# A change to a kernel

A Trainium2 kernel in Tile. Each change is traced through the code before it is run; then its result is given, and at the end why.

## The inputs

From the reference program:

~~~python
kernel_name = 'mk_seq_preln_d1_jaxref_r8_7dd5a8'
~~~

The reference program's inputs, by name, type and shape:

~~~text
L0_attn_x: float32 [8, 512, 128]
L0_attn_A: float32 [128, 128]
L0_attn_B: float32 [128, 128]
L0_attn_C: float32 [128, 128]
L0_attn_gamma: float32 [128]
L0_attn_beta: float32 [128]
L0_ffn_Wqkv: float32 [6, 128, 3072]
L0_ffn_q_scale: float32 [6, 64]
L0_ffn_k_scale: float32 [6, 64]
L0_ffn_Wo: float32 [6, 1024, 128]
L0_ffn_ln_g: float32 [6, 128]
L0_ffn_ln_b: float32 [6, 128]
L0_ffn_W1: float32 [6, 128, 682]
L0_ffn_b1: float32 [6, 682]
L0_ffn_W2: float32 [6, 341, 128]
L0_ffn_b2: float32 [6, 128]
~~~

## The kernel

This version passes the check below. Parts that the changes do not touch are left out, as marked.

~~~python
from contextlib import ExitStack
import concourse.bass as bass
import concourse.tile as tile
from concourse import mybir
from concourse._compat import with_exitstack
F32 = mybir.dt.float32
BF16 = mybir.dt.bfloat16
AF = mybir.ActivationFunctionType
ALU = mybir.AluOpType
AX = mybir.AxisListType
PSUM = bass.MemoryType.PSUM
B, S, D = 8, 512, 128
P = 128
DEPTH = 6
HEADS = 16
DH = 64
WINDOW = 32
INNER = HEADS * DH
DI = 341
KC = [(0, 128), (128, 128), (256, 85)]
EPS = 1e-5
QK_SCALE = 8.0
NEG = -1.0e30
NPAIR = HEADS // 2
GP = 4
NG = NPAIR // GP
QB = 32
KB = QB + WINDOW
NT = S // P
NBLK = S // QB
BT = P // QB
VW = DH + 1
QU = DH // 2
NU = 4
# ... lines 35 to 40 stand in the diff
    ctx: ExitStack,
    tc: tile.TileContext,
    x: bass.AP,
    abc_t: bass.AP,
    gamma: bass.AP,
    beta: bass.AP,
# ... lines 47 to 57 left out
):
    nc = tc.nc
    const = ctx.enter_context(tc.tile_pool(name="const", bufs=1))
    state = ctx.enter_context(tc.tile_pool(name="state", bufs=1))
    wpool = ctx.enter_context(tc.tile_pool(name="weights", bufs=1))
    ident = const.tile([P, P], F32, name="ident")
    nc.sync.dma_start(ident, eye)
    dram = ctx.enter_context(
# ... lines 66 to 83 stand in the diff
    nc.scalar.dma_start(rope_sb, rope)
    mask_sb = const.tile([P, 2, GP, KB], BF16, name="mask_sb")
    nc.scalar.dma_start(mask_sb, mask)
    ident_b = const.tile([P, P], BF16, name="ident_b")
    nc.vector.tensor_copy(ident_b, ident)
# ... lines 89 to 104 stand in the diff
    sel_sb = const.tile([P, QU], F32, name="sel_sb")
# ... lines 106 to 113 stand in the diff
    nc.vector.memset(ones_d, 1.0 / D)
    xT = state.tile([P, B, S], F32, name="xT")
    def load_qk(l, g):
        w = wpool.tile([P, NU, 2, P], F32, tag=f"wqk{g}", name=f"wqk{l}_{g}")
        c = g * NU * 2 * P
        nc.sync.dma_start(
            w.rearrange("p u h c -> p (u h c)"), w_qkv[l, :, c : c + NU * 2 * P]
# ... lines 121 to 131 left out
    def load_ffn_weights(l):
        w1 = wpool.tile([P, 2 * DI], F32, tag="w1", name=f"w1_{l}")
        nc.sync.dma_start(w1, w_1[l])
        w2 = wpool.tile([P, 3, D], F32, tag="w2", name=f"w2_{l}")
        nc.sync.dma_start(
            w2[:, :2, :], w_2[l, : 2 * P, :].rearrange("(c p) d -> p c d", p=P)
# ... lines 138 to 260 stand in the diff
                for t in range(NT):
# ... lines 262 to 267 stand in the diff
                    for i in "xay"
                )
                if inside:
                    self.y = nt[:, :, :, 4:8]
                nc.vector.tensor_scalar(self.x, nt[:, :, :, :4], floor, None, op)
            def solve(self):
# ... lines 274 to 277 left out
                for k in range(3):
                    nc.vector.scalar_tensor_tensor(a, x, -0.5, y, ALU.mult, ALU.mult)
                    nc.vector.tensor_mul(a, a, y)
                    nc.vector.scalar_tensor_tensor(
                        y if k < 2 else rk[:, :, :, :4], a, 1.5, y, ALU.add, ALU.mult
                    )
        def norms_by_row(nm):
            kt = mm(f"kt_{nm}")
            for t in range(NT):
                nc.tensor.transpose(
                    kt[:, t * P : (t + 1) * P],
# ... lines 289 to 304 stand in the diff
                sq = tmp.tile([P, 2, S], F32, tag="sq", name=f"sq_{nm}", bufs=4)
                t = tmp.tile([P, 2, S], F32, tag="t", name=f"t_{nm}", bufs=4)
                raw = mm(f"rawa_{nm}")
# ... lines 308 to 322 stand in the diff
                nm = f"{self.nm}_{c}"
                raw = mm(f"rawb_{nm}")
# ... lines 325 to 339 stand in the diff
                for half in range(2):
                    for c in range(NU):
                        nc.tensor.matmul(
                            nsq[c * QU : (c + 1) * QU, :],
                            sel_sb,
                            self.sqs[c][:, half, :],
                            start=(half == 0),
# ... lines 347 to 382 stand in the diff
                for j in range(2):
                    k0 = (4 * k + 2 * j + 1) * QB
                    for par in range(2):
                        nc.tensor.matmul(
                            ps[par * KB : (par + 1) * KB, j],
                            self.xs[:, k0 : k0 + KB],
                            self.wv[:, par * GP * DH : (par + 1) * GP * DH],
                            start=True,
# ... lines 391 to 396 stand in the diff
                )
            def between(self, m):
                w = 8 * m
                up = min(w + 9, NBLK)
                for r0 in range(0, P, KB):
                    lo, hi = slice(r0, r0 + QB), slice(r0 + QB, r0 + KB)
                    nc.sync.dma_start(
                        self.v[hi, w : w + 7 : 2], self.v[lo, w + 1 : w + 8 : 2]
                    )
                    nc.sync.dma_start(
                        self.v[lo, w + 2 : up : 2], self.v[hi, w + 1 : up - 1 : 2]
                    )
            def mask(self, t):
                sct = scp.tile([P, 2, S], F32, tag="sc", name=f"sc_{self.nm}_{t}")
                self.sc = sct[:, :, : GP * KB].rearrange("p a (i k) -> p a i k", k=KB)
                for blk in range(2):
                    for par in range(2):
                        rows = slice(par * DH, (par + 1) * DH)
# ... lines 415 to 421 stand in the diff
                        )
            def scores(self, t, pairs):
                for i in pairs:
                    for blk in range(BT):
# ... lines 426 to 439 stand in the diff
                nc.vector.reduce_max(mx, self.sc, AX.X)
                self.e = ep.tile([P, GP, 2, KB], F32, tag="e", name=f"e_{nm}")
                nc.vector.tensor_sub(
                    self.e.rearrange("p i a k -> p a i k"),
                    self.sc,
                    mx.unsqueeze(3).to_broadcast([P, 2, GP, KB]),
                )
            def exps(self):
                nc.scalar.activation(self.e, self.e, AF.Exp, scale=QK_SCALE)
            def turn(self, t):
                nm = f"{self.nm}_{t}"
                tp = accp.tile([P, GP, P], F32, tag="acc", name=f"tp_{nm}")
                for i in range(GP):
# ... lines 453 to 458 stand in the diff
                if pairs[0] == 0:
                    self.avs = [
                        accp.tile(
                            [P, GP, P], F32, tag="acc", name=f"av_{self.nm}_{t}_{par}"
# ... lines 463 to 465 left out
                for i in pairs:
                    for blk in range(BT):
                        for par, av in enumerate(self.avs):
                            rows = slice(par * KB, (par + 1) * KB)
                            nc.tensor.matmul(
                                av[blk * QB : (blk + 1) * QB, i, :VW],
                                self.eT[rows, i, blk * QB : (blk + 1) * QB],
                                self.v[rows, BT * t + blk, i, :],
                                start=True,
# ... lines 475 to 480 stand in the diff
                    [P, GP, 2, DH], F32, tag="ao", name=f"ao_{nm}", bufs=2
                )
                for par, av in enumerate(self.avs):
                    rc = small.tile([P, GP], F32, tag="rc", name=f"rc_{nm}_{par}")
                    nc.vector.reciprocal(rc, av[:, :, DH])
                    nc.vector.tensor_mul(
                        self.ao[t][:, :, par, :],
                        av[:, :, :DH],
                        rc.unsqueeze(2).to_broadcast([P, GP, DH]),
                    )
            def turn_back(self, t):
                if t == 0:
                    self.aoT = aop.tile([P, GP, S], F32, tag="ao", name=f"aoT_{self.nm}")
                at = accp.tile([P, GP, P], F32, tag="acc", name=f"at_{self.nm}_{t}")
                for i in range(GP):
# ... lines 496 to 501 stand in the diff
                for c in range(GP):
                    nc.tensor.matmul(
                        self.yp,
                        wo[:, self.g * GP + c, :],
                        self.aoT[:, c, :],
# ... lines 507 to 514 stand in the diff
                self.w1, self.w2 = ws
            def pair(self, tag, bufs, nm, j):
                return tmp.tile(
                    [P, 2, S], F32, tag=tag, name=f"{nm}_{self.nm}_{j}", bufs=bufs
                )
            def shift(self):
                self.ctr = []
                for j in range(0, GP, 2):
                    xs = self.pair("xf", 2, "xf", j)
                    b = self.b0 + j
                    nc.vector.memset(xs[D // 2 :, :, 0:1], 0.0)
                    nc.sync.dma_start(xs[: D // 2], xT[: D // 2, b : b + 2, :])
                    nc.sync.dma_start(
                        xs[D // 2 :, :, 1:], xT[D // 2 :, b : b + 2, : S - 1]
                    )
                    self.ctr += [xs[:, i, :] for i in range(2)]
# ... lines 531 to 554 left out
            def biases(self):
                bp = mm(f"bp_{self.nm}")
                for h in range(2):
                    for k, (k0, kn) in enumerate(KC):
                        nc.tensor.matmul(
                            bp[:kn, 3 * h + k : 3 * h + k + 1],
                            self.w1[:, h * DI + k0 : h * DI + k0 + kn],
                            par_sb[:, self.l, 5:6],
                            start=True,
                            stop=True,
                            skip_group_check=True,
                        )
                self.b1 = small.tile([P, 6], F32, tag="b1", name=f"b1_{self.nm}", bufs=1)
                nc.vector.tensor_copy(self.b1, par_sb[:, self.l, 7:13])
                for h in range(2):
                    for k, (k0, kn) in enumerate(KC):
                        c = slice(3 * h + k, 3 * h + k + 1)
                        nc.vector.tensor_add(self.b1[:kn, c], bp[:kn, c], self.b1[:kn, c])
# ... lines 573 to 614 left out
                gl = tmp.tile([P, S], F32, tag="bs", name=f"gl_{nm}")
# ... lines 616 to 624 left out
            def output(self, j, prs):
                b = self.b0 + j
                yp = accp.tile([P, S], F32, tag="acc", name=f"yf_{self.nm}_{j}")
                for k, (k0, kn) in enumerate(KC):
                    nc.tensor.matmul(
                        yp,
                        self.w2[:kn, k, :],
                        prs[j, k - k % 2][:kn, k % 2, :],
                        start=(k == 0),
                        stop=(k == len(KC) - 1),
                    )
                nc.vector.scalar_tensor_tensor(
                    xT[:, b, :],
                    yp,
                    par_sb[:, self.l, 6:7],
                    xT[:, b, :],
# ... lines 641 to 658 stand in the diff
            if n + 2 < len(todo):
                if t == 1 or n + 2 not in groups:
                    begin(n + 2)
                two = groups.get(n + 2)
            last, lt = (cur, t - 1) if t > 0 else (old, NT - 1)
            back, bt = (cur, t - 2) if t > 1 else (old, NT - 2 + t)
            fill = [[] for _ in range(5)]
            if one and t == 0:
                fill[0] = [one.sums]
                fill[1] = [one.norms, lambda: one.values(0), lambda: one.inv.solve()]
                fill[2] = [lambda: one.values(1), lambda: one.between(0)]
                fill[3] = [lambda: one.values(2)]
            if feed and t == 0:
                fill[4] = fill[2] + fill[3]
                fill[2] = [lambda: feed.centre((0, 1))]
# ... lines 674 to 680 stand in the diff
            if old and t == 1:
                fill[3] = [lambda: old.project(wo)]
            if two and t >= 2:
                u = 2 * t - 4
                fill[0] = [lambda: two.unit_a(u)]
                fill[1] = [lambda: two.unit_b(u)]
                fill[2] = [lambda: two.unit_a(u + 1)]
                fill[3] = [lambda: two.unit_b(u + 1)]
            if one and t == 3:
                fill[4] = [lambda: one.values(3), lambda: one.between(1)]
            if feed and t == 1:
                fill[4] = [feed.norms_back]
            if feed and t == 2:
                fill[4] = fill[2] + fill[3]
                fill[3] = fill[1]
                fill[2] = fill[0]
# ... lines 697 to 705 stand in the diff
            if cur:
                cur.mask(t)
                cur.scores(t, (0, 1))
            run(1)
            if cur:
                cur.scores(t, (2, 3))
# ... lines 712 to 714 left out
                feed.apply()
            if cur:
                cur.less_max(t)
            if feed and t == 1:
# ... lines 719 to 727 stand in the diff
                one.finish(1)
                if not feed:
                    one.finish(2)
                    one.finish(3)
# ... lines 732 to 739 left out
            if old and t == 1:
                old.add()
            if one and t == 3 and renew(n + 1):
                l, _, g = todo[n + 1]
                wv[g] = load_v(l + 1, g)
# ... lines 745 to 772 stand in the diff
            feed.shift()
            feed.centre(range(GP))
            feed.sums()
            feed.norms()
# ... lines 777 to 779 left out
        for b in range(B):
            tp = mm(f"otp_{b}")
# ... lines 782 to 785 left out
            xr = tmp.tile([P, NT, D], F32, tag="sq", name=f"xr_{b}", bufs=4)
# ... lines 787 to 790 left out
def _constants():
# ... lines 792 to 794 left out
    half = np.arange(0, DH, 2, dtype=f)
# ... lines 796 to 800 left out
    scale = base[None, :] ** power[:, None]
# ... lines 802 to 804 left out
    rope = np.stack([np.stack([np.tile(a.T, (4, 1)) for a in t], 1) for t in tabs], 1)
    rope = rope.astype(f)
# ... lines 807 to 809 left out
    first = band & ((r >= QB) | (c >= WINDOW))
# ... lines 811 to 831 left out
    qk = w[:, :, : 2 * INNER].reshape(DEPTH, D, 2, NG, 2, 4, 2, QU)
    qk = qk.transpose(0, 1, 3, 2, 4, 6, 5, 7).reshape(DEPTH, D, 2 * INNER)
# ... lines 834 to 836 left out
    b1 = col(i["L0_ffn_b1"])
    for base in (0, DI):
        for k0, kn in KC:
# ... lines 840 to 871 left out
~~~

## The check

Each version is built for the chip and then run in the instruction-level simulator with its race detector on. The run must end, and the outputs must be finite and agree with the reference within bounds. A version can fail by a data race, a semaphore race, a deadlock, NaN or inf, wrong values, a read of memory that it has not written, or a refusal by the build. The simulator fills memory that was never written with NaN and refuses most reads of bytes that still belong to an earlier tile. Tile gives a tile its slot at its first write; tiles of one tag take their slots in the order in which the code first writes them, while other ready work may be reordered; a deadlock over slots is found when the kernel is built. The race detector takes semaphore waits and drains, with what follows from them, as order. Queue order serves between TensorE's matmuls and transposes, except in the row-tile case below; on another engine it does not order a compute instruction's write after an earlier compute instruction's read, whatever the distance. It also counts as data races, when nothing orders them, two engines on one PSUM bank and 32-partition quadrant, reads included; two matmuls from different row tiles of one tiling mode into one bank and quadrant; and two Pool instructions in which different Q7 cores both read or both write the same 16 partitions, the cores being counted from each operand's start partition. A wait on an engine's compute instruction covers its earlier compute instructions. Most reads of SBUF or PSUM bytes last written under another tensor's name are refused, padding included.

## Change 1, to the kernel above

~~~diff
--- before.py
+++ after.py
@@ -35,6 +35,8 @@
 RSQRT_SEED = float(0x5F3759DF)
 I32 = mybir.dt.int32
 TB = 64
+PACE = 0.35
+KT = WINDOW + P
 PL = 13
 @with_exitstack
 def mk_seq_preln_kernel(
@@ -66,18 +68,10 @@
         tc.tile_pool(name="dram", bufs=1, space=bass.MemoryType.DRAM)
     )
     x1_d = dram.tile([P, NT, B, D], F32, name="x1_d")
-    s1x = tc.tile_pool(name="s1x", bufs=1)
-    s1p = s1x.__enter__()
-    x1 = s1p.tile([P, NT, B, D], F32, name="x1")
-    for c in range(S // P):
-        nc.sync.dma_start(
-            x1[:, c], x[:, c * P : (c + 1) * P, :].rearrange("b p d -> p b d")
-        )
-    abc = s1p.tile([P, 3, P], F32, name="abc")
-    nc.sync.dma_start(abc, abc_t)
-    gb = s1p.tile([P, 2, D], F32, name="gb")
-    nc.scalar.dma_start(gb[:, 0, :], gamma.partition_broadcast(P))
-    nc.scalar.dma_start(gb[:, 1, :], beta.partition_broadcast(P))
+    xn_d = dram.tile([P, NT, B, D], F32, name="xn_d")
+    xnT_d = dram.tile([P, NT, P, B], F32, name="xnT_d")
+    kh_d = dram.tile([4, P, GP, NT, WINDOW], F32, name="kh_d")
+    vh_d = dram.tile([4, 2, QB, NT, GP, VW], F32, name="vh_d")
     par_sb = const.tile([P, DEPTH, PL], F32, name="par_sb")
     nc.scalar.dma_start(par_sb, params)
     rope_sb = const.tile([P, 2, 3, S], F32, name="rope_sb")
@@ -89,16 +83,16 @@
     vbufs = []
     for i in range(2):
         vb = const.tile([P, NBLK, GP, VW], F32, name=f"vbuf{i}")
-        nc.gpsimd.memset(vb[:, 0], 0.0)
+        nc.gpsimd.memset(vb, 0.0)
         nc.gpsimd.memset(vb[:, :, :, DH:], 1.0)
         vbufs.append(vb)
     xbufs, kbufs = [], []
     for i in range(2):
         xb_ = const.tile([P, WINDOW + S], F32, name=f"xbuf{i}")
-        nc.gpsimd.memset(xb_[:, : WINDOW + 1], 0.0)
+        nc.gpsimd.memset(xb_, 0.0)
         xbufs.append(xb_)
-        kb_ = const.tile([P, GP, WINDOW + S], F32, name=f"kbuf{i}")
-        nc.gpsimd.memset(kb_[:, :, :WINDOW], 0.0)
+        kb_ = const.tile([P, GP, NT, KT], F32, name=f"kbuf{i}")
+        nc.gpsimd.memset(kb_[:, :, :, :WINDOW], 0.0)
         kbufs.append(kb_)
     rk = const.tile([P, NT, NU, QU], F32, name="rk")
     nc.gpsimd.memset(rk, 0.0)
@@ -106,8 +100,6 @@
     nc.scalar.dma_start(sel_sb, sel)
     selt_sb = const.tile([P, P], F32, name="selt_sb")
     nc.scalar.dma_start(selt_sb, sel_t)
-    epsb = const.tile([P, 1], F32, name="epsb")
-    nc.vector.memset(epsb, EPS)
     centre_sb = const.tile([P, P], F32, name="centre_sb")
     nc.vector.tensor_scalar_sub(centre_sb, ident, 1.0 / D)
     ones_d = const.tile([P, QU], F32, name="ones_d")
@@ -138,123 +130,216 @@
         )
         nc.sync.dma_start(w2[: DI - 2 * P, 2, :], w_2[l, 2 * P :, :])
         return w1, w2
+    s1w = wpool.tile([P, 2 * DI], F32, tag="w1", name="s1w")
+    abc = s1w[:, : 3 * P].rearrange("p (i c) -> p i c", i=3)
+    nc.sync.dma_start(abc, abc_t)
+    gb = s1w[:, 3 * P : 5 * P].rearrange("p (i c) -> p i c", i=2)
+    nc.scalar.dma_start(gb[:, 0, :], gamma.partition_broadcast(P))
+    nc.scalar.dma_start(gb[:, 1, :], beta.partition_broadcast(P))
     wqk = [load_qk(0, g) for g in range(NG)]
     wv = [load_v(0, g) for g in range(NG)]
     wo = load_wo(0)
-    ffn_w = load_ffn_weights(0)
-    with tc.tile_pool(name="s1", bufs=1) as s1, tc.tile_pool(
-        name="s1w", bufs=3
-    ) as s1w, tc.tile_pool(name="s1ps", bufs=2, space=PSUM) as s1ps:
-        def layernorm(dst, src, nm):
-            mv = s1w.tile([P, B, 2], F32, tag="mv", name=f"mv_{nm}")
-            for b in range(B):
-                st = s1w.tile([P, 6], F32, tag="st", name=f"st_{nm}_{b}", bufs=6)
-                nc.vector.bn_stats(st, src[:, b, :])
-                nc.vector.bn_aggr(mv[:, b, :], st)
-            sd = s1w.tile([P, B], F32, tag="sd", name=f"sd_{nm}")
-            nc.scalar.activation(sd, mv[:, :, 1], AF.Sqrt, bias=epsb)
-            rs = s1w.tile([P, B], F32, tag="rs", name=f"rs_{nm}")
-            nc.vector.reciprocal(rs, sd)
-            for b in range(B):
+    with tc.tile_pool(name="qk", bufs=2) as qkp, tc.tile_pool(
+        name="ao", bufs=1
+    ) as aop, tc.tile_pool(name="tmp", bufs=2) as tmp, tc.tile_pool(
+        name="e", bufs=1
+    ) as ep, tc.tile_pool(name="small", bufs=4) as small, tc.tile_pool(
+        name="rec", bufs=1
+    ) as recp, tc.tile_pool(name="acc", bufs=2, space=PSUM) as accp, tc.tile_pool(
+        name="sc", bufs=1, space=PSUM
+    ) as scp, ExitStack() as mms:
+        recs = ExitStack()
+        mmp = recs.enter_context(tc.tile_pool(name="mm3", bufs=3, space=PSUM))
+        xbp = recs.enter_context(tc.tile_pool(name="xb", bufs=1, space=PSUM))
+        def mm(nm):
+            return mmp.tile([P, S], F32, tag="mm", name=nm)
+        class Recurrence:
+            def __init__(self):
+                self.t, self.work, self.posted = 0, 0.0, 0
+                self.pieces, self.held = [], False
+                self.edge = recp.tile([P, B, NT], F32, name="edge")
+                self.hT = recp.tile([P, P, B], F32, name="hT")
+                self.xnT = {}
+            def load(self, c, src, nm, tag, bufs):
+                o = tmp.tile([P, B, D], F32, tag=tag, name=f"{nm}_{c}", bufs=bufs)
+                nc.sync.dma_start(o, src)
+                return o
+            def x_of(self, c):
+                return x[:, c * P : (c + 1) * P, :].rearrange("b p d -> p b d")
+            def stats(self, src, nm, bs=range(B)):
+                if bs[0] == 0:
+                    self.mv = small.tile([P, B, 2], F32, tag="mv", name=f"mv_{nm}", bufs=1)
+                mv = self.mv
+                for b in bs:
+                    st = small.tile([P, 6], F32, tag="st", name=f"st_{nm}_{b}", bufs=4)
+                    nc.vector.bn_stats(st, src[:, b, :])
+                    nc.vector.bn_aggr(mv[:, b, :], st)
+            def rsqrt(self, nm):
+                x_, y, a = (
+                    small.tile([P, B], F32, tag=f"r{i}", name=f"{i}_{nm}", bufs=1)
+                    for i in "xya"
+                )
+                nc.vector.tensor_scalar_add(x_, self.mv[:, :, 1], EPS)
                 nc.vector.tensor_scalar(
-                    dst[:, b, :],
-                    src[:, b, :],
-                    mv[:, b, 0:1],
-                    rs[:, b : b + 1],
-                    ALU.subtract,
-                    ALU.mult,
-                )
-        def to_feature_major(src, put, nm):
-            for q in range(B // 4):
-                tp = s1ps.tile([P, 4, P], F32, tag="tp", name=f"tp_{nm}_{q}")
+                    y.bitcast(I32), x_.bitcast(I32), -0.5, RSQRT_SEED, ALU.mult, ALU.add
+                )
+                for _ in range(3):
+                    nc.vector.scalar_tensor_tensor(a, x_, -0.5, y, ALU.mult, ALU.mult)
+                    nc.vector.tensor_mul(a, a, y)
+                    nc.vector.scalar_tensor_tensor(y, a, 1.5, y, ALU.add, ALU.mult)
+                self.rs = y
+            def normalise(self, dst, src, bs=range(B)):
+                for b in bs:
+                    nc.vector.tensor_scalar(
+                        dst[:, b, :],
+                        src[:, b, :],
+                        self.mv[:, b, 0:1],
+                        self.rs[:, b : b + 1],
+                        ALU.subtract,
+                        ALU.mult,
+                    )
+            def turned(self, src, nm, q):
+                tp = mm(f"rt_{nm}_{q}")
                 for j in range(4):
-                    nc.tensor.transpose(tp[:, j, :], src[:, 4 * q + j, :], ident)
-                put(q, tp)
-        xn = s1.tile([P, S // P, B, D], F32, name="xn")
-        xnT = s1.tile([P, S, B], F32, name="xnT")
-        hT = s1.tile([P, S, B], F32, name="hT")
-        for c in range(S // P):
-            layernorm(xn[:, c], x1[:, c], f"a{c}")
-            def put(q, tp, c=c):
-                nc.vector.tensor_copy(
-                    xnT[:, c * P : (c + 1) * P, 4 * q : 4 * q + 4].rearrange(
-                        "p t b -> p b t"
-                    ),
-                    tp,
-                )
-            to_feature_major(xn[:, c], put, f"a{c}")
-        def project(k):
-            xb = s1ps.tile([P, TB, B], F32, tag="xb", name=f"xb_{k}")
-            nc.tensor.matmul(
-                xb.rearrange("p t b -> p (t b)"),
-                abc[:, 1, :],
-                xnT[:, k * TB : (k + 1) * TB, :].rearrange("p t b -> p (t b)"),
-                start=True,
-                stop=True,
-            )
-            return xb
-        xb = project(0)
-        for k in range(S // TB):
-            nxt = project(k + 1) if k + 1 < S // TB else None
-            for tl in range(TB):
-                t = k * TB + tl
+                    nc.tensor.transpose(
+                        tp[:, j * P : (j + 1) * P], src[:, 4 * q + j, :], ident
+                    )
+                return tp.rearrange("p (b t) -> p b t", b=4)
+            def first(self, c):
+                nm = f"a{c}"
+                xc = self.load(c, self.x_of(c), "xc", "t", 4)
+                xn = tmp.tile([P, B, D], F32, tag="sq", name=f"xn_{c}", bufs=4)
+                if c:
+                    xnT = tmp.tile([P, P, B], F32, tag="u", name=f"xnT_{c}")
+                else:
+                    xnT = self.xnT[0] = recp.tile([P, P, B], F32, tag="xnT", name="xnT_0")
+                def a():
+                    self.stats(xc, nm)
+                def b():
+                    self.rsqrt(nm)
+                    self.normalise(xn, xc)
+                    nc.sync.dma_start(xn_d[:, c], xn)
+                def d():
+                    for q in range(B // 4):
+                        nc.vector.tensor_copy(
+                            xnT[:, :, 4 * q : 4 * q + 4].rearrange("p t b -> p b t"),
+                            self.turned(xn, nm, q),
+                        )
+                    if c:
+                        nc.sync.dma_start(xnT_d[:, c], xnT)
+                return [a, b, d]
+            def step(self):
+                t = self.t
+                c, tl = divmod(t, P)
+                k = tl % TB
+                if k == 0:
+                    self.xb = xbp.tile([P, TB, B], F32, tag="xb", name=f"xb_{t}")
+                    nc.tensor.matmul(
+                        self.xb.rearrange("p t b -> p (t b)"),
+                        abc[:, 1, :],
+                        self.xnT[c][:, tl : tl + TB, :].rearrange("p t b -> p (t b)"),
+                        start=True,
+                        stop=True,
+                    )
+                    if tl and c + 1 < NT:
+                        self.xnT[c + 1] = recp.tile(
+                            [P, P, B], F32, tag="xnT", name=f"xnT_{c + 1}"
+                        )
+                        nc.sync.dma_start(self.xnT[c + 1], xnT_d[:, c + 1])
                 if t > 0:
                     nc.tensor.matmul(
-                        xb[:, tl, :],
+                        self.xb[:, k, :],
                         abc[:, 0, :],
-                        hT[:, t - 1, :],
+                        self.hT[:, (t - 1) % P, :],
                         start=False,
                         stop=True,
                         skip_group_check=True,
                     )
-                nc.scalar.activation(hT[:, t, :], xb[:, tl, :], AF.Tanh)
-            xb = nxt
-        for c in range(S // P):
-            o = s1w.tile([P, B, D], F32, tag="o", name=f"o_{c}")
-            for q in range(B // 4):
-                yp = s1ps.tile([P, 4, D], F32, tag="yp", name=f"yp_{c}_{q}")
+                nc.scalar.activation(self.hT[:, tl, :], self.xb[:, k, :], AF.Tanh)
+                self.t, self.work = t + 1, 0.0
+                if tl == P - TB // 2:
+                    self.o = self.load(c, xn_d[:, c], "o", "xf", 2)
+                    self.x1 = self.load(c, self.x_of(c), "x1", "xf", 2)
+                if tl == P - 1:
+                    self.queue(c)
+                    self.held = True
+            def output(self, c, o, q):
+                yp = mm(f"yp_{c}_{q}")
                 for j in range(4):
                     nc.tensor.matmul(
-                        yp[:, j, :],
-                        hT[:, c * P : (c + 1) * P, 4 * q + j],
+                        yp[:, j * D : (j + 1) * D],
+                        self.hT[:, :, 4 * q + j],
                         abc[:, 2, :],
                         start=True,
                         stop=True,
-                    )
-                nc.vector.tensor_add(
-                    o[:, 4 * q : 4 * q + 4, :], yp, xn[:, c, 4 * q : 4 * q + 4, :]
-                )
-            layernorm(o, o, f"b{c}")
-            nc.gpsimd.tensor_mul(
-                o, o, gb[:, 0, :].unsqueeze(1).to_broadcast([P, B, D])
-            )
-            nc.gpsimd.tensor_add(
-                o, o, gb[:, 1, :].unsqueeze(1).to_broadcast([P, B, D])
-            )
-            nc.gpsimd.tensor_add(x1[:, c], x1[:, c], o)
-            nc.sync.dma_start(x1_d[:, c], x1[:, c])
-            x2 = s1w.tile([P, B, D], F32, tag="o", name=f"x2_{c}")
-            layernorm(x2, x1[:, c], f"c{c}")
-            def put2(q, tp, c=c):
-                nc.scalar.copy(xT[:, 4 * q : 4 * q + 4, c * P : (c + 1) * P], tp)
-            to_feature_major(x2, put2, f"c{c}")
-    s1x.__exit__(None, None, None)
-    with tc.tile_pool(name="qk", bufs=2) as qkp, tc.tile_pool(
-        name="ao", bufs=2
-    ) as aop, tc.tile_pool(name="tmp", bufs=2) as tmp, tc.tile_pool(
-        name="e", bufs=1
-    ) as ep, tc.tile_pool(name="small", bufs=4) as small, tc.tile_pool(
-        name="mm", bufs=4, space=PSUM
-    ) as mmp, tc.tile_pool(name="acc", bufs=2, space=PSUM) as accp, tc.tile_pool(
-        name="sc", bufs=1, space=PSUM
-    ) as scp:
-        def mm(nm):
-            return mmp.tile([P, S], F32, tag="mm", name=nm)
-        def shifted(b):
-            xs = xbufs[b % 2]
+                        skip_group_check=True,
+                    )
+                oq = o[:, 4 * q : 4 * q + 4, :]
+                nc.vector.tensor_add(oq, yp.rearrange("p (b d) -> p b d", b=4), oq)
+                if q:
+                    self.held = False
+            def queue(self, c):
+                o, x1 = self.o, self.x1
+                def scale(bs):
+                    g, b = (
+                        gb[:, i : i + 1, :].to_broadcast([P, B // 2, D]) for i in range(2)
+                    )
+                    nc.vector.tensor_mul(o[:, bs, :], o[:, bs, :], g)
+                    nc.vector.tensor_add(o[:, bs, :], o[:, bs, :], b)
+                def add():
+                    nc.vector.tensor_add(x1, x1, o)
+                    nc.sync.dma_start(x1_d[:, c], x1)
+                def turn(q):
+                    tp = self.turned(o, f"c{c}", q)
+                    sq = slice(4 * q, 4 * q + 4)
+                    nc.scalar.copy(xT[:, sq, c * P : (c + 1) * P], tp)
+                    nc.scalar.copy(self.edge[D // 2 :, sq, c], tp[D // 2 :, :, P - 1])
+                    if q:
+                        self.posted = c + 1
+                def norm(dst, src, nm):
+                    for b in range(0, B, 2):
+                        yield lambda b=b: self.stats(src, nm, (b, b + 1)), False
+                    yield lambda: self.rsqrt(nm), False
+                    for b in range(0, B, 4):
+                        yield lambda b=b: self.normalise(dst, src, range(b, b + 4)), False
+                self.pieces = [(lambda q=q: self.output(c, o, q), True) for q in range(2)]
+                self.pieces += norm(o, o, f"b{c}")
+                self.pieces += [(lambda: scale(slice(0, 4)), False)]
+                self.pieces += [(lambda: scale(slice(4, 8)), False), (add, False)]
+                self.pieces += norm(o, x1, f"c{c}")
+                self.pieces += [(lambda q=q: turn(q), True) for q in range(2)]
+            def piece(self, bank=True):
+                if self.pieces and (bank or not self.pieces[0][1]):
+                    self.pieces.pop(0)[0]()
+            def tick(self, us):
+                self.work += us
+                late = self.t % P == P - TB // 2 and self.pieces
+                if self.t < S and self.work >= PACE and not self.held and not late:
+                    self.step()
+            def need(self, c):
+                while self.posted <= c:
+                    if self.pieces:
+                        self.piece()
+                    else:
+                        self.step()
+        rec = Recurrence()
+        def shifted(b, buf):
+            xs = xbufs[buf]
             nc.sync.dma_start(xs[: D // 2, WINDOW:], xT[: D // 2, b, :])
             nc.sync.dma_start(xs[D // 2 :, WINDOW + 1 :], xT[D // 2 :, b, : S - 1])
             return xs
+        def shifted_chunk(c, h, buf):
+            xs = xbufs[buf][:, WINDOW:].rearrange("p (s k) -> p s k", k=P)
+            b, t = h * GP, c * P
+            nc.sync.dma_start(xs[: D // 2], xT[: D // 2, b : b + GP, t : t + P])
+            nc.sync.dma_start(
+                xs[D // 2 :, :, 1:], xT[D // 2 :, b : b + GP, t : t + P - 1]
+            )
+            if c:
+                nc.vector.tensor_copy(
+                    xs[D // 2 :, :, 0], rec.edge[D // 2 :, b : b + GP, c - 1]
+                )
+            return xbufs[buf]
         class Norms:
             def __init__(self, ns, op, floor, nm, inside):
                 nt = mm(f"nt_{nm}")
@@ -262,6 +347,7 @@
                     nc.tensor.transpose(
                         nt[:, t * P : (t + 1) * P], ns[:, t * P : (t + 1) * P], ident
                     )
+                rec.tick(0.6)
                 nt = nt.rearrange("p (t c j) -> p t c j", c=NU, j=QU)
                 self.x, self.a, self.y = (
                     small.tile([P, NT, NU, 4], F32, tag=f"n{i}", name=f"{i}_{nm}", bufs=2)
@@ -289,16 +375,38 @@
                     rk[:, t].rearrange("p c j -> p (c j)"),
                     ident,
                 )
+            rec.tick(0.6)
             kn = tmp.tile([P, S], F32, tag="ns", name=f"kn_{nm}")
             nc.scalar.copy(kn, kt)
             return kn
         class Group:
             def __init__(self, n, l, b, g, xs):
                 self.l, self.b, self.g, self.xs = l, b, g, xs
-                self.nm = f"{l}_{b}_{g}"
+                self.n, self.nm = n, f"{l}_{b}_{g}"
                 self.wqk, self.wv = wqk[g], wv[g]
                 self.v, self.kT = vbufs[n % 2], kbufs[n % 2]
                 self.sqs, self.ts, self.ao = {}, {}, {}
+            def rope(self, isk, i):
+                return rope_sb[:, isk, i : i + 2, :]
+            def wide(self, t):
+                return t
+            def twice(self, a):
+                return a.unsqueeze(1).to_broadcast([P, 2, S])
+            def keys(self):
+                kT = self.kT.rearrange("p i s k -> p i (s k)")
+                return kT[:, :, WINDOW : WINDOW + S]
+            def key_rows(self, t, blk):
+                kT = self.kT.rearrange("p i s k -> p i (s k)")
+                k0 = t * P + blk * QB
+                return kT[:, :, k0 : k0 + KB]
+            def first(self, t):
+                return t == 0
+            def out(self):
+                return xT[:, self.b, :]
+            def turn_halves(self, t, raw, scale, isk):
+                nc.vector.scalar_tensor_tensor(
+                    t, self.twice(raw), scale, self.rope(isk, 1), ALU.mult, ALU.mult
+                )
             def unit_a(self, c):
                 isk = c // 2
                 nm = f"{self.nm}_{c}"
@@ -308,15 +416,9 @@
                 nc.tensor.matmul(
                     raw, self.wqk[:, c, 0], self.xs[:, WINDOW:], start=True, stop=True
                 )
+                rec.tick(0.9)
                 nc.scalar.activation(sq[:, 0], raw, AF.Square)
-                nc.vector.scalar_tensor_tensor(
-                    t,
-                    raw.unsqueeze(1).to_broadcast([P, 2, S]),
-                    par_sb[:, self.l, 2 * isk : 2 * isk + 1],
-                    rope_sb[:, isk, 1:3, :],
-                    ALU.mult,
-                    ALU.mult,
-                )
+                self.turn_halves(t, raw, par_sb[:, self.l, 2 * isk : 2 * isk + 1], isk)
                 self.sqs[c], self.ts[c] = sq, t
             def unit_b(self, c):
                 isk = c // 2
@@ -325,15 +427,14 @@
                 nc.tensor.matmul(
                     raw, self.wqk[:, c, 1], self.xs[:, WINDOW:], start=True, stop=True
                 )
+                rec.tick(0.9)
                 nc.scalar.activation(self.sqs[c][:, 1], raw, AF.Square)
                 bs = tmp.tile([P, S], F32, tag="bs", name=f"bs_{nm}")
                 nc.scalar.activation(
                     bs, raw, AF.Copy, scale=par_sb[:, self.l, 2 * isk + 1 : 2 * isk + 2]
                 )
                 u = tmp.tile([P, 2, S], F32, tag="u", name=f"u_{nm}")
-                nc.gpsimd.tensor_mul(
-                    u, rope_sb[:, isk, 0:2, :], bs.unsqueeze(1).to_broadcast([P, 2, S])
-                )
+                nc.gpsimd.tensor_mul(self.wide(u), self.rope(isk, 0), self.twice(bs))
                 nc.gpsimd.tensor_add(self.ts[c], self.ts[c], u)
             def sums(self):
                 nsq = mm(f"nsq_{self.nm}")
@@ -347,36 +448,40 @@
                             stop=(half == 1),
                             skip_group_check=True,
                         )
+                    rec.tick(0.93)
                 self.ns = tmp.tile([P, S], F32, tag="ns", name=f"ns_{self.nm}")
                 nc.scalar.copy(self.ns, nsq)
             def norms(self):
                 self.inv = Norms(self.ns, ALU.max, 1e-24, self.nm, True)
             def norms_back(self):
                 self.kn = norms_by_row(self.nm)
-            def spread(self):
+            def spread(self, cs):
                 nm = self.nm
-                self.qT = qkp.tile([P, GP, S], F32, tag="qT", name=f"qT_{nm}")
-                self.bcs = []
-                for c in range(NU):
-                    bc = mm(f"bc_{nm}_{c}")
+                if cs[0] == 0:
+                    self.qT = qkp.tile([P, GP, S], F32, tag="qT", name=f"qT_{nm}")
+                    self.bcs = {}
+                for c in cs:
+                    self.bcs[c] = mm(f"bc_{nm}_{c}")
                     rows = slice(c * QU, (c + 1) * QU)
                     nc.tensor.matmul(
-                        bc, selt_sb[rows], self.kn[rows], start=True, stop=True
-                    )
-                    self.bcs.append(bc)
+                        self.bcs[c], selt_sb[rows], self.kn[rows], start=True, stop=True
+                    )
+                    rec.tick(0.25)
             def finish(self, c):
                 isk, hg = divmod(c, 2)
                 t = self.ts[c]
                 nc.vector.tensor_mul(
                     t, t, self.bcs[c].unsqueeze(1).to_broadcast([P, 2, S])
                 )
-                dst = self.kT[:, :, WINDOW:] if isk else self.qT
+                dst = self.keys() if isk else self.qT
                 for pi in range(2):
                     for half in range(2):
-                        nc.sync.dma_start(
-                            dst[half::2, 2 * hg + pi, :],
-                            t[pi * DH : (pi + 1) * DH, half, :],
-                        )
+                        src = t[pi * DH : (pi + 1) * DH, half, :]
+                        if isk:
+                            src = self.as_keys(src)
+                        nc.sync.dma_start(dst[half::2, 2 * hg + pi], src)
+            def as_keys(self, a):
+                return a
             def values(self, k):
                 pst = mm(f"vps_{self.nm}_{k}")
                 ps = pst.rearrange("p (j c) -> p j c", j=2)
@@ -391,6 +496,7 @@
                             stop=True,
                             skip_group_check=True,
                         )
+                    rec.tick(0.5)
                 nc.scalar.copy(
                     self.v[:, 4 * k + 1 : 4 * k + 4 : 2, :, :DH],
                     ps.rearrange("p j (i d) -> p j i d", d=DH),
@@ -415,7 +521,7 @@
                         nc.tensor.matmul(
                             self.sc[blk * DH : (blk + 1) * DH, par],
                             ident_b[rows, rows],
-                            mask_sb[rows, min(2 * t + blk, 1)],
+                            mask_sb[rows, 0 if blk == 0 and self.first(t) else 1],
                             start=True,
                             stop=False,
                             skip_group_check=True,
@@ -426,14 +532,16 @@
                         for par in range(2):
                             rows = slice(par * DH, (par + 1) * DH)
                             q0 = t * P + blk * QB
+                            kT = self.key_rows(t, blk)
                             nc.tensor.matmul(
                                 self.sc[blk * QB : (blk + 1) * QB, par, i, :],
                                 self.qT[rows, i, q0 : q0 + QB],
-                                self.kT[rows, i, q0 : q0 + KB],
+                                kT[rows, i, :],
                                 start=False,
                                 stop=True,
                                 skip_group_check=True,
                             )
+                rec.tick(0.4)
             def less_max(self, t):
                 nm = f"{self.nm}_{t}"
                 mx = small.tile([P, 2, GP], F32, tag="mx", name=f"mx_{nm}")
@@ -453,6 +561,7 @@
                     nc.tensor.transpose(
                         tp[:, i, :], self.e[:, i].rearrange("p a k -> p (a k)"), ident
                     )
+                rec.tick(0.5)
                 self.eT = ep.tile([P, GP, P], F32, tag="eT", name=f"eT_{nm}")
                 nc.scalar.copy(self.eT, tp)
             def average(self, t, pairs):
@@ -475,6 +584,7 @@
                                 stop=True,
                                 skip_group_check=True,
                             )
+                rec.tick(0.4)
             def divide(self, t):
                 nm = f"{self.nm}_{t}"
                 self.ao[t] = ep.tile(
@@ -496,6 +606,7 @@
                     nc.tensor.transpose(
                         at[:, i, :], self.ao[t][:, i].rearrange("p a d -> p (a d)"), ident
                     )
+                rec.tick(0.5)
                 nc.scalar.copy(self.aoT[:, :, t * P : (t + 1) * P], at)
             def project(self, wo):
                 self.yp = mm(f"yo_{self.nm}")
@@ -507,8 +618,66 @@
                         start=(c == 0),
                         stop=(c == GP - 1),
                     )
+                    rec.tick(0.86)
             def add(self):
-                nc.vector.tensor_add(xT[:, self.b, :], self.yp, xT[:, self.b, :])
+                out = self.out()
+                nc.vector.tensor_add(out, self.as_keys(self.yp), out)
+        class ChunkGroup(Group):
+            def __init__(self, n, c, h, g, xs):
+                super().__init__(n, 0, f"c{c}h{h}", g, xs)
+                self.c, self.h = c, h
+                self.place = 2 * h + g
+            def rope(self, isk, i):
+                r = rope_sb[:, isk, i : i + 2, self.c * P : (self.c + 1) * P]
+                return r.unsqueeze(2).to_broadcast([P, 2, NT, P])
+            def wide(self, t):
+                return t.rearrange("p h (s k) -> p h s k", k=P)
+            def twice(self, a):
+                return self.as_keys(a).unsqueeze(1).to_broadcast([P, 2, NT, P])
+            def as_keys(self, a):
+                return a.rearrange("p (s k) -> p s k", k=P)
+            def turn_halves(self, t, raw, scale, isk):
+                for half in range(2):
+                    nc.vector.scalar_tensor_tensor(
+                        self.as_keys(t[:, half]),
+                        self.as_keys(raw),
+                        scale,
+                        self.rope(isk, 1)[:, half],
+                        ALU.mult,
+                        ALU.mult,
+                    )
+            def keys(self):
+                return self.kT[:, :, :, WINDOW:]
+            def key_rows(self, t, blk):
+                return self.kT[:, :, t, blk * QB : blk * QB + KB]
+            def first(self, t):
+                return self.c == 0
+            def out(self):
+                b = self.h * GP
+                return xT[:, b : b + GP, self.c * P : (self.c + 1) * P]
+            def finish(self, c):
+                super().finish(c)
+                if c == 3 and self.c:
+                    nc.sync.dma_start(self.kT[:, :, :, :WINDOW], kh_d[self.place])
+            def between(self, m):
+                w = 8 * m
+                for j, r0 in enumerate(range(0, P, KB)):
+                    lo, hi = slice(r0, r0 + QB), slice(r0 + QB, r0 + KB)
+                    nc.sync.dma_start(
+                        self.v[hi, w : w + 7 : 2], self.v[lo, w + 1 : w + 8 : 2]
+                    )
+                    nc.sync.dma_start(
+                        self.v[lo, w + 2 : w + 7 : 4], self.v[hi, w + 1 : w + 6 : 4]
+                    )
+                    if m == 0 and self.c:
+                        nc.sync.dma_start(self.v[lo, 0::4], vh_d[self.place, j])
+            def keep(self):
+                if self.c + 1 < NT:
+                    nc.sync.dma_start(kh_d[self.place], self.kT[:, :, :, P:])
+                    for j, r0 in enumerate(range(0, P, KB)):
+                        nc.sync.dma_start(
+                            vh_d[self.place, j], self.v[r0 + QB : r0 + KB, 3::4]
+                        )
         class Feed:
             def __init__(self, l, b0, ws):
                 self.l, self.b0, self.nm = l, b0, f"{l}_{b0}"
@@ -641,18 +810,31 @@
                     ALU.add,
                     ALU.add,
                 )
-        todo = [(l, b, g) for l in range(DEPTH) for b in range(B) for g in range(NG)]
+        parts = [(0, 0), (0, 1), (1, 0), (1, 1), (2, 0), (3, 0), (2, 1), (3, 1)]
+        todo = [(0, part, g) for part in parts for g in range(NG)]
+        todo += [(l, b, g) for l in range(1, DEPTH) for b in range(B) for g in range(NG)]
+        GL = B * NG
+        NREC = 9
         groups = {}
         xs = None
         def begin(n):
             nonlocal xs
             l, b, g = todo[n]
+            buf = (n // 2) % 2
+            if l == 0:
+                c, h = b
+                if g == 0:
+                    rec.need(c)
+                    xs = shifted_chunk(c, h, buf)
+                groups[n] = ChunkGroup(n, c, h, g, xs)
+                return
+            if n < GL + 4 and g == 0:
+                nc.vector.memset(xbufs[buf][D // 2 :, WINDOW : WINDOW + 1], 0.0)
             if g == 0:
-                xs = shifted(b)
+                xs = shifted(b, buf)
             groups[n] = Group(n, l, b, g, xs)
         def renew(n):
-            l, b, g = todo[n]
-            return b == B - 1 and l + 1 < DEPTH
+            return n % GL >= GL - 2 and n + 2 < len(todo)
         def slot(n, t, feed=None):
             cur, one, two = groups.get(n), groups.get(n + 1), None
             old = groups.get(n - 1)
@@ -674,7 +856,10 @@
                 fill[3] = [lambda: feed.centre((2, 3))]
             if one and t == 1:
                 fill[0] = [one.norms_back]
-                fill[1] = [one.spread, lambda: one.finish(0)]
+                fill[1] = [lambda: one.spread(range(4)), lambda: one.finish(0)]
+                if n < NREC:
+                    fill[1] = [lambda: one.spread((0, 1, 2)), lambda: one.finish(0)]
+                    fill[2] = [lambda: one.spread((3,))]
             if feed and t == 1:
                 fill[0] += [feed.sums]
                 fill[1] = [feed.norms] + fill[1]
@@ -697,9 +882,14 @@
                 fill[0], fill[1] = [], [lambda: one.values(3), lambda: one.between(1)]
             if feed and t == 3:
                 fill[4] = []
+            until = rec.t + 11
             def run(k):
                 for f in fill[k]:
                     f()
+                if t != 1 or k == 0:
+                    rec.piece()
+                elif k < 4:
+                    rec.piece(False)
             run(0)
             if last:
                 last.turn(lt)
@@ -719,9 +909,11 @@
                 feed.inv.solve()
             if back:
                 back.turn_back(bt)
-            if cur:
+            if cur and n >= NREC:
                 cur.exps()
             run(2)
+            if cur and n < NREC:
+                cur.exps()
             if last:
                 last.average(lt, (0, 1))
             if one and t == 1:
@@ -745,28 +937,51 @@
             if two and t == 3 and renew(n + 2):
                 l, _, g = todo[n + 2]
                 wqk[g] = load_qk(l + 1, g)
+            if one and t == 3 and one.l == 0:
+                one.keep()
+            while rec.t < min(until, S) and not rec.held:
+                rec.step()
         with tc.manual_schedule():
+            ahead = rec.first(0)
+            for f in ahead:
+                f()
+            ahead = [f for c in range(1, NT) for f in rec.first(c)]
+            while rec.t < P:
+                if rec.t % 8 == 7 and ahead:
+                    ahead.pop(0)()
+                rec.step()
+            for _ in range(2):
+                rec.piece()
+            while rec.posted == 0:
+                rec.piece()
+                rec.step()
             for t in (2, 3):
                 slot(-2, t)
             feed = soon = None
             for n in range(-1, len(todo) + 1):
-                l, b, g = todo[n + 1] if n + 1 < len(todo) else (0, 0, 0)
+                m, l = n % GL, n // GL
+                if n == NREC:
+                    rec.need(NT - 1)
+                    recs.close()
+                    mmp = mms.enter_context(tc.tile_pool(name="mm", bufs=4, space=PSUM))
+                    ffn_w = load_ffn_weights(0)
                 for t in range(NT):
-                    if t == 3 and g == 1 and b == GP:
-                        soon = Feed(l, 0, ffn_w)
-                        soon.biases()
-                        biases = soon.b1
-                        soon.shift()
-                    if t == 3 and g == 1 and b == 0 and l > 0:
-                        soon = Feed(l - 1, GP, ffn_w)
-                        soon.b1 = biases
-                        soon.shift()
+                    if t == 3 and n < len(todo) - 1:
+                        if n == 12 or (m == 8 and l > 0):
+                            soon = Feed(l, 0, ffn_w)
+                            soon.biases()
+                            biases = soon.b1
+                            soon.shift()
+                        if m == 0 and l > 0:
+                            soon = Feed(l - 1, GP, ffn_w)
+                            soon.b1 = biases
+                            soon.shift()
                     slot(n, t, feed)
                     if feed and t == 2 and feed.b0 == GP:
                         ffn_w = load_ffn_weights(feed.l + 1)
                 feed, soon = soon, None
                 old = groups.pop(n - 1, None)
-                if old and old.b == B - 1 and old.g == 1 and old.l + 1 < DEPTH:
+                if old and old.n % GL == GL - 1 and old.n + 1 < len(todo):
                     wo = load_wo(old.l + 1)
             feed = Feed(DEPTH - 1, GP, ffn_w)
             feed.b1 = biases
~~~

### Trace

1. The hunks, in order.
 - Constants: adds `PACE` and `KT = WINDOW + P` = 160.
 - Setup: drops pool `s1x` (`x1`, `abc`, `gb`) and adds DRAM tiles `xn_d`, `xnT_d`, `kh_d`, `vh_d`.
 - Buffers: memsets all of `vb` and `xb_`. `kb_` becomes `[P, GP, NT, KT]`. `epsb` goes.
 - `s1w` under tag `w1` carries `abc` and `gb`. The stage-1 pools go.
 - `ao` has bufs=1. New pools are `rec` (SBUF), `mm3` and `xb` (PSUM), with `mm` opened later.
 - `Recurrence` adds steps, pieces and ticks. It uses tags `t`, `sq`, `u`, `xf`, `mv`, `st`, `rx`, `ry`, `ra`.
 - `shifted_chunk`, the `Group` hooks and `ChunkGroup` are new. `spread` is split in two.
 - The `todo` order, `begin`, `renew`, `slot` and the main loop change.

2. PSUM banks. `mm3` takes 3, `xb` (64·8·4 = 2048 B) 1, `acc` 2, and `sc` `[P,2,S]` 2: eight in all. `recs.close()` returns four and `mm` takes four. The two closed pools are the top ones, so the order nests.

3. Do three `mm` banks suffice at t=1? `spread((0,1,2))` fills three, `finish(0)` reads bc0, and `spread((3,))` follows in `fill[2]`. Could a recurrence piece claim a bank in between? After k=1..3 only `rec.piece(False)` runs, which skips bank pieces, and `step` uses only `xb`. At t=0 the `y` inside `nt` lives to `inv.solve()` in the same fill, beside one `vps`. This closes.

4. The recurrence. At t=0 `xb` is projected with start=True; `hT[:,0]` is a tanh of it. At t=64 the new `xb` waits for the tanh of t=63; the projection reads `xnT[0]`, then `xnT_1` loads into the single slot. Is `xnT_d[:,1]` written by then? `ahead` has nine entries, popped at t=7,15,...,71, and d of chunk 1 is the third, at t=23. At t=127 `step` sets `held` after `queue(0)`, and `hT[:,0]` is rewritten only after both outputs have been popped. The chain orders each tanh against the next matmul in the `xb` bank.

5. Slot deadlock on `xf` (2 slots, `o` and `x1`). At tl=96 new ones are loaded; if old pieces remained, the load would wait on later code. `tick` tests `late`, but the final `while rec.t < min(until, S)` does not. Pieces number 2+7+3+7+2 = 21. A slot pops five, or about four at t=1, so the 19 after the outputs take about five slots. A slot steps at least 11 and about 15 at most (t=0: sums 2, norms 1, values 6, scores and the others 6). Five slots give about 75, under the 97 needed. `need` empties the pieces before stepping. This closes.

6. `s1w` and `w1_0` share one slot. `load_ffn_weights(0)` comes after `rec.need(NT - 1)`, whose last piece sets `posted` = 4, so every reader of `abc` and `gb` precedes it. 640 of 682 floats are used, all written by the three DMAs.

7. Chunk indices. `shifted_chunk` fills columns 1.. of the upper half; column 0 comes from `edge` for c>0 and from the full memset for c=0 (buffers 0 and 1). `edge` holds the value before attention. Groups 16 and 18 clear column `WINDOW` again.
 Keys: `kT[:, :, t, blk*32 : blk*32+64]` spans positions from 32 before; `keep` saves columns 128..159, the last 32 positions. Place 2h+g of group 8 is kept in slot 7 at t=3 and read by group 10's `finish(3)` in slot 9.
 Values: `between` copies hi 1,5 to lo 2,6, and `vh_d` supplies lo 0,4,8,12 from hi 3,7,11,15. Chunk 0 has zeros there, masked by index 0. Later layers see finite leftovers under the same mask.

8. Feeds. Group 11, the last with h=0, adds in slot 12 at t=1, before `Feed(0,0).shift()` at t=3. Group 16 is begun in slot 14, after feed slot 13. `aoT` with one slot: the old one's `project` is at t=1 and the new first write at t=2. These orders hold; feed lines that are left out could use `aop` too.

9. SBUF per partition, with everything live. The Trainium skill's SBUF page gives 224 KiB active less 16 KiB descriptor scratch, about 208 KiB: 212,992 B.
 - const: ident 512, par 320, rope 12288, mask 1024, ident_b 256, vbufs 33280, xbufs 4352, kbufs 2·10240 = 20480, rk 2048, sel 128, selt 512, centre 512, ones 128. Sum 75,840.
 - xT 16384: 92,224.
 - weights: wqk 8192, wv 4096 and wo 4096 (inferred from their indexing), w1 2752, w2 1536: 112,896.
 - qT 2·8192, ao 8192: 137,472.
 - tmp: sq 16384, t 16384, u 8192, ns 4096, bs 4096, xf 8192 = 57,344: 194,816.
 - e: e 2048, eT 2048, ao 4096: 203,008.
 - small: rc 128, mx 128, nx/na/ny 1536, mv 64, rx/ry/ra 96, st 128, b1 32 = 2112: 205,120.
 - rec: edge 128, hT 4096, xnT 4096 = 8320: 213,440.

10. Does the same sum admit the version before? Take off rec 8320, kbuf growth 3072 and the new small tags 288; add 8192 for the second `ao` slot and 32 for `epsb`. That gives 209,984, which fits with about 2,800 B over. After the change the printed tags alone exceed 212,992 by 448 B. Only `ny` (512 B), if it took no slot, would bring it under; yet `inside` is a parameter, which suggests a caller needing `y` in SBUF. Left-out lines can only add tags.

11. Weighing. The orderings, slots, indices and masks traced above close. The finding is the space total: 448 B beyond the limit, with `rec` the pool that crosses it. The margin is thin, since the limit is given as approximate and two weight shapes are inferred. The forecast is a refusal by the build for space; the alternative is a pass, in which the riskiest access, the `xf` reload at tl=96, is closed by the piece count of step 5.

Verdict before the run: the build refuses it (chance of passing: 44 in 100).

### Result

The version was refused by the build.

~~~text
ValueError: Not enough space for pool "rec" with 8.125 kb per partition, max_allocated=0 in MemoryType.SB. There was 7.53125 kb per partition left
  Pool allocated at kernel.py:146
  line 1084, in kernel: mk_seq_preln_kernel(tc, **args)
~~~

## Trying a fix

Steps 9 to 11 found this: pool `rec` needs 8.125 kb (8320 B), but 7.53125 kb (7712 B) is left. The shortage is 608 B against the traced 448. A repair must free 608 B; `nx`, `na`, `ny` are double-buffered needlessly.

~~~diff
--- before.py
+++ after.py
@@ -351,5 +351,5 @@
                 nt = nt.rearrange("p (t c j) -> p t c j", c=NU, j=QU)
                 self.x, self.a, self.y = (
-                    small.tile([P, NT, NU, 4], F32, tag=f"n{i}", name=f"{i}_{nm}", bufs=2)
+                    small.tile([P, NT, NU, 4], F32, tag=f"n{i}", name=f"{i}_{nm}", bufs=1)
                     for i in "xay"
                 )
~~~

Each `n` tile is 256 B, so three single slots free 768 B and leave 160 B beyond `rec`. A group's `norms` and `solve` both end at t=0; `feed.norms` and `feed.inv.solve()` follow at t=1, and results go to `rk`. No later first write precedes an earlier last use. If `ny` takes no slot, only 512 B are freed and the build refuses again. Faults hidden behind the refusal remain the larger risk. Chance of passing: 70 in 100.

The patched version passed the check.

The run confirms the space cure, by the simulator only and on no chip: the build accepts the pools and the outputs stay within bounds. As 512 B would not have sufficed, `ny` does take slots. The patch gives up the second slot of `nx`, `na` and `ny` and keeps the rest of the change; that feed's norms fit one slot rests partly on left-out lines. The `ao` tag in `divide`, 2048 B per slot, is another place.

## Why change 1 failed

SBUF per partition must hold all pools open at once; the message gives what was left when `rec` was to be placed. Before the change, the stage-1 pools `s1x`, `s1` and `s1w` were closed before `qk`, `ao`, `tmp`, `e` and `small` opened, so their bytes were reused. The change opens `rec` beside those five and grows `kb_` by 3072 B over two buffers; the 8192 B given back by pool `ao` do not suffice.

On a chip. The build refuses this version, so no program exists and nothing reaches a chip.

The trace in hindsight. The forecast before change 1 was right, by the true cause; step 9 decided it. Its shortage of 448 B fell short of the build's own 608 B. Step 10's doubt whether `ny` takes a slot is settled: it does. Steps 9 and 10 rested partly on inferred weight shapes and an approximate limit.

Step 11 is false in "The orderings, slots, indices and masks traced above close". Step 7 noted that `vh_d` supplies lo 12. In slot n at t=0, `one.between(0)` writes `self.v[lo, 0::4]`, block 12 included, before `last.average(lt, (0, 1))` reads block 12 of the same `vbufs` entry for `old`. Where `old` has `c` above 0, the mask does not hide that block. The patched version keeps this order and still passed, so the check's bounds did not expose it; the pass does not prove those values right.

To carry over. When a change keeps a new pool open beside all the main pools, add up every tag times its `bufs` in bytes against the partition limit. When buffers alternate by `n % 2`, check each early write against the last tile that the previous owner has yet to read; a pass within bounds does not settle that.
